# A change to a kernel

A Trainium2 kernel in raw Bass. Each change is traced through the code before it is run; then its result is given, and at the end why.

## The inputs

From the reference program:

~~~python
kernel_name = 'mk_gps_d2_gnn_r16_9e2c30'
~~~

The reference program's inputs, by name, type and shape:

~~~text
x: float32 [3125, 256]
src: int32 [100000]
dst: int32 [100000]
L0_gnn_Wq: float32 [2, 256, 256]
L0_gnn_Wk: float32 [2, 256, 256]
L0_gnn_Wv: float32 [2, 256, 256]
L0_gnn_Wo: float32 [2, 256, 256]
L0_gnn_ln_g: float32 [2, 256]
L0_gnn_ln_b: float32 [2, 256]
L0_gnn_w1: float32 [256, 1024]
L0_gnn_b1: float32 [1024]
L0_gnn_w2: float32 [1024, 256]
L0_gnn_b2: float32 [256]
L0_mix_w_qkv: float32 [768, 256, 5]
L0_mix_bn_gamma: float32 [768]
L0_mix_bn_beta: float32 [768]
L0_mix_w_dw: float32 [768, 1, 5]
L0_mix_w_pw: float32 [768, 32, 1]
L0_mix_w_res: float32 [256, 512, 1]
L0_mix_b_res: float32 [256]
L0_ffn_attention_mask: float32 [8, 1, 1, 256]
L0_ffn_wr: float32 [256, 1]
L0_ffn_br: float32 [1]
L0_ffn_w1: float32 [256, 1024]
L0_ffn_b1: float32 [1024]
L0_ffn_w2: float32 [1024, 256]
L0_ffn_b2: float32 [256]
L1_gnn_W: float32 [256, 256]
L1_mix_Wq: float32 [4, 256, 256]
L1_mix_Wk: float32 [4, 256, 256]
L1_mix_Wv: float32 [4, 256, 256]
L1_mix_Wo: float32 [4, 256, 256]
L1_mix_bo: float32 [4, 256]
L1_mix_ln1_g: float32 [4, 256]
L1_mix_ln1_b: float32 [4, 256]
L1_mix_W1: float32 [4, 256, 1024]
L1_mix_b1: float32 [4, 1024]
L1_mix_W2: float32 [4, 1024, 256]
L1_mix_b2: float32 [4, 256]
L1_mix_ln2_g: float32 [4, 256]
L1_mix_ln2_b: float32 [4, 256]
L1_ffn_W_gat: float32 [256, 16]
L1_ffn_att_src: float32 [4, 4]
L1_ffn_att_dst: float32 [4, 4]
L1_ffn_b_gat: float32 [16]
L1_ffn_ln_gamma: float32 [16]
L1_ffn_ln_beta: float32 [16]
L1_ffn_W1: float32 [4, 256, 512]
L1_ffn_b1: float32 [4, 512]
L1_ffn_W2: float32 [4, 512, 256]
L1_ffn_b2: float32 [4, 256]
L1_ffn_edge_index: int32 [2, 65536]
~~~

## The kernel

This version passes the check below. Parts that the changes do not touch are left out, as marked.

~~~python
from contextlib import ExitStack, contextmanager
import math
import numpy as np
import concourse.bass as bass
from concourse import mybir
F32 = mybir.dt.float32
I32 = mybir.dt.int32
BF16 = mybir.dt.bfloat16
ALU = mybir.AluOpType
ACT = mybir.ActivationFunctionType
AX = mybir.AxisListType.X
N, D, E = 3125, 256, 100000
P = 125
NT = N // P
ET = E // P
NV = 832
HEADS, DK = 8, 32
ROW = 2 * D
WIDE = HEADS * (DK + 1) + 1
GG = 4
GROUPS = NV // GG
BIG = 1.0e30
SLOTS = 4
# ... lines 24 to 29 stand in the diff
E2 = 65536
MAXNORM = float(np.float32(1.0) - np.float32(1e-5))
ATANH_MAX = 0.5 * math.log((1.0 + MAXNORM) / (1.0 - MAXNORM))
class Names:
    pass
class Fetch:
    def __init__(self, nc, name):
        self.sem, self.due = nc.alloc_semaphore("fetched_" + name), 0
    def start(self, eng, pairs):
        for dst, dram in pairs:
            eng.dma_start(dst, dram, allow_slow_non_contiguous=True).then_inc(self.sem, 16)
# ... lines 41 to 43 left out
def fetching(*sets):
    def side(block, s):
        @block.sync
        def _(sp):
            for fetch, pairs in sets:
                fetch.start(sp, pairs)
    return side
def together(*sides):
    def side(block, s):
        for one in sides:
            one(block, s)
    return side
# ... lines 56 to 71 left out
def before(eng, sem, t, unit=1, more=0, light=False):
    (eng.wait_ge if light else hold_on(eng))(sem, (t + 1) * unit + more)
def this(eng, sem, t, unit=1, more=0, light=False):
    (eng.wait_ge if light else hold_on(eng))(sem, (t + 2) * unit + more)
def landed(eng, sem, t, unit, light=False):
    (eng.wait_ge if light else hold_on(eng))(sem, (t + 1) * unit)
class Steps:
    def __init__(self, eng, sem, t=None, per=0):
        self.eng, self.sem, self.t, self.per, self.n = eng, sem, t, per, 0
# ... lines 81 to 119 left out
    g.ones = sb("ones", [128, 128])
# ... lines 121 to 126 left out
    g.w1 = sb("w1", [128, 2048])
    g.w2 = sb("w2", [128, 2048])
    g.vec = sb("vec", [128, 64])
    g.brow = sb("brow", [1, 256])
    g.stage = sb("stage", [P, 512])
    g.ht = sb("ht", [128, MIX])
    g.h1 = sb("h1", [128, 2 * MIX])
    g.o = sb("o", [P, MIX])
    g.ps = ctx.enter_context(nc.psum_tensor("ps", [128, 8, 512], F32))
# ... lines 136 to 138 left out
    g.mlp_w, g.proj_w, g.out_w, g.conv_w, g.small_a, g.small_b = (
        Fetch(nc, n) for n in ("mlp", "proj", "out", "conv", "small_a", "small_b"))
# ... lines 141 to 185 left out
    last = v(1000, 8, 100)
# ... lines 187 to 328 left out
                V.tensor_copy(g.relv[:, out], b[:, 256:256 + VP]).then_inc(s["kept"], 1)
# ... lines 330 to 348 left out
            low.totals(nc.tensor, s["summed"])
# ... lines 350 to 360 left out
    for n, row in enumerate((g.pe_steer, g.act_steer)):
# ... lines 362 to 365 left out
def layernorm(nc, g, x, out, gamma=None, beta=None, side=None):
    O3 = None if out is None else out.rearrange("p (t n) -> p t n", t=NT)
    mean, var, rstd, shift = (g.stat[:, k * NT:(k + 1) * NT] for k in range(4))
# ... lines 369 to 372 left out
    half = 15
    with phase(nc, g, "step", "counted", "var_ready", "std_ready", "ready", "scaled", "loaded", "side_a", "side_b") as (block, s):
# ... lines 375 to 378 left out
            def _(sp):
                sp.dma_start(g.o[:, 0:D], gamma.partition_broadcast(P)).then_inc(s["loaded"], 16)
                sp.dma_start(g.o[:, D:2 * D], beta.partition_broadcast(P)).then_inc(s["loaded"], 16)
# ... lines 382 to 397 left out
            V.scalar_tensor_tensor(shift, mean, -1.0, rstd, ALU.mult, ALU.mult).then_inc(s["ready"], 1)
# ... lines 399 to 412 left out
        def _(act):
# ... lines 414 to 418 left out
            with act.Fori(0, (NT - half) // 5) as i:
                for n in range(5):
                    t = i * 5 + (half + n)
                    nc.scalar.activation(col(out, t, D), col(x, t, D), ACT.Identity, bias=col(shift, t),
                                         scale=col(rstd, t)).then_inc(s["scaled"], 1)
def laps(eng, n, unrolled):
    if unrolled:
        yield from range(n)
    else:
# ... lines 428 to 434 stand in the diff
    stage_ = [g.stage[:, u * C:(u + 1) * C] for u in range(2)]
    hT_ = [g.ht[:, u * nk * P:(u + 1) * nk * P].rearrange("p (k r) -> p k r", r=P) for u in range(2)]
    psT_ = [g.ps[:, u, 0:nk * P].rearrange("p (k r) -> p k r", r=P) for u in range(2)]
    h1 = g.h1[:, 0:8 * P].rearrange("p (j r) -> p j r", r=P)
    def up(j):
        return g.ps[:, 2 + j // half, (j % half) * P:(j % half + 1) * P]
    unroll = unroll or weave
    def all_here(eng):
        if loads:
            eng.wait_ge(s["loaded"], 16 * len(loads))
        for fetch in ready:
            fetch.wait(eng)
    with phase(nc, g, "loaded", "staged", "turned", "fetched", "up_a", "up_b", "act_a", "act_b", "down",
# ... lines 448 to 451 left out
        def _(sp):
            for dst, dram in loads:
                sp.dma_start(dst, dram, allow_slow_non_contiguous=True).then_inc(s["loaded"], 16)
            if tables:
                n = 16 * len(tables)
                written = (s["written_a"], s["written_b"])
                for q in written:
                    sp.sem_inc(q, n)
                def put(t, u):
# ... lines 461 to 470 stand in the diff
        def _(act):
# ... lines 472 to 480 left out
            def round_(t, u, ahead):
# ... lines 482 to 484 left out
                if hidden:
                    for j in range(nj):
                        if j % half == 0:
# ... lines 488 to 494 stand in the diff
            stage(1, 1)
            if hidden:
                all_here(act)
            for i in laps(act, NT // 2 - 1, unroll):
# ... lines 499 to 504 left out
        def _(pe):
# ... lines 506 to 508 left out
            pe.sem_inc(s["down"], 1)
# ... lines 510 to 514 left out
            def round_(t, u, last):
                hT = hT_[u]
                this(pe, s["fetched"], t)
# ... lines 518 to 524 stand in the diff
                            if weave:
                                weave.sum_pair(t, 1 if j == nj - 1 else 0)
                if not last:
                    turn(t + 1, 1 - u)
                lhs = [h1[:, j, :] for j in range(nj)] if hidden else [hT[:, k, :] for k in range(nk)]
                for wt, ps in outs:
                    for m, left in enumerate(lhs):
                        if hidden and m % half == 0:
# ... lines 533 to 539 stand in the diff
            turn(0, 0)
            all_here(pe)
            for i in laps(pe, NT // 2, unroll):
# ... lines 543 to 577 left out
class Scatter:
    BATCH = 8
    def __init__(self, nc, rows, places, values):
        self.nc, self.rows, self.places, self.values = nc, rows.rearrange("(n o) -> n o", o=1), places, values
# ... lines 582 to 587 left out
    def send(self, pool, first, count):
        B = self.BATCH
# ... lines 590 to 598 left out
    def beside(self, count):
        first = self.take(count)
        def side(block, s):
            @block.gpsimd
            def _(pool):
                self.send(pool, first, count)
        return side
# ... lines 606 to 608 left out
class Ranking:
    def __init__(self, nc, g, at, buckets, windows):
# ... lines 611 to 620 left out
        self.count, self.first, self.through = (g.view(at + 128 + 64 * n, 64) for n in range(3))
        self.size, self.size_i, self.end, self.low = (g.view(at + 320 + 32 * n, 32) for n in range(4))
        self.floor = g.view(at + 448, 1)
        self.ran, self.marked, self.added = (nc.alloc_semaphore(f"{n}_{buckets}") for n in ("ran", "marked", "added"))
# ... lines 625 to 685 left out
        self.blank = g.view(33000 + 6 * EC, TILES).bitcast(I32)
# ... lines 687 to 690 left out
        for raw, row in ((self.raw_d, 1), (self.raw_s, 0)):
# ... lines 692 to 723 left out
class RankByHigh(Ranking):
    def __init__(self, nc, g, d, scatter):
# ... lines 726 to 728 left out
        self.counts, self.summed, self.steps = (nc.alloc_semaphore(f"high_{n}") for n in ("counts", "summed", "steps"))
        with phase(nc, g, "loaded", "tri", "step") as (block, s):
            @block.sync
            def _(sp):
                scatter.all_landed(sp)
                sp.dma_start(self.packed, d.by_low.rearrange("(p c) -> p c", p=128)).then_inc(s["loaded"], 16)
            @block.gpsimd
            def _(pool):
                self.triangle(pool, s["tri"])
            @block.vector
            def _(dve):
                V = nc.vector
                step = Steps(dve, s["step"])
                dve.wait_ge(s["loaded"], 16)
                step(V.tensor_scalar(high_i, self.packed, 18, None, ALU.logical_shift_right))
                step(V.tensor_copy(self.key, high_i))
# ... lines 745 to 779 left out
def add_into(ps, dst, coef, width=D):
    def finish(V, t, u):
        return V.scalar_tensor_tensor(col(dst, t, width), ps[u], col(coef, t), col(dst, t, width), ALU.mult, ALU.add)
    return finish
def mm_weights(buf, n):
    return lambda k: buf[:, k * n:(k + 1) * n]
# ... lines 786 to 789 left out
def copy_into(ps, dst, rows=None):
    def finish(V, t, u):
        return V.tensor_copy(rows[u] if dst is None else col(dst, t, D), ps[u])
    return finish
def big_weights(g, w1, w2):
    H = w1.shape[1]
    return [(w3(g.w1, 2, H), split_k(w1, 2)), (w3(g.w2, H // 128, D), split_k(w2, H // 128))]
def small_weights(g, b1, b2):
    return [(g.vec[:, 0:b1.shape[0] // 128], b1.rearrange("(j p) -> p j", p=128)), (g.brow[:, :], b2.rearrange("(a n) -> a n", a=1))]
def proj_weights(buf, ws):
    return [(w3(buf[:, 512 * n:512 * (n + 1)], 2, D), split_k(w, 2)) for n, w in enumerate(ws)]
# ... lines 801 to 811 stand in the diff
    step(V.tensor_scalar(out, out, limit, 1.0, ALU.mult, ALU.min))
def mix(nc, g, xn, x, w_qkv, gamma, beta, w_dw, w_pw, w_res, b_res, scatter, next_weights):
# ... lines 814 to 821 left out
        def _(act):
            nc.scalar.activation(g.b2, xn, ACT.Square).then_inc(s["squared"], 1)
            act.wait_ge(s["summed"], 1)
            nc.scalar.activation(nq, n2, ACT.Sqrt).then_inc(s["rooted"], 1)
            act.wait_ge(s["ready"], 1)
            nc.scalar.activation(za, n2, ACT.Ln, bias=1.0, scale=1.0)
            nc.scalar.activation(zb, n2, ACT.Ln, bias=1.0, scale=-1.0).then_inc(s["logged"], 1)
# ... lines 829 to 833 left out
            V.tensor_reduce(n2, S3, AX, ALU.add).then_inc(s["summed"], 1)
# ... lines 835 to 837 left out
            V.tensor_scalar(n2, nq, MAXNORM, None, ALU.min).then_inc(s["ready"], 1)
# ... lines 839 to 843 left out
    psA = g.ps[:, 2, 0:4 * P].rearrange("p (j r) -> p j r", r=P)
# ... lines 845 to 850 left out
        def _(act):
            act.sem_inc(s["staged"], 1)
            with act.Fori(0, NT) as t:
                before(act, s["turned"], t)
                nc.scalar.activation(g.stage[:, 0:D], col(xn, t, D), ACT.Copy, scale=col(s1, t)).then_inc(s["staged"], 1)
# ... lines 856 to 876 left out
            dve.sem_inc(s["kept"], 1)
# ... lines 878 to 883 left out
                nc.vector.tensor_copy(H3[:, 4:6, bass.ds(t * P, P)], psB).then_inc(s["kept"], 1)
# ... lines 885 to 891 left out
        def _(sp):
            for a, b in ((gb, gamma), (bb, beta), (dw, w_dw[2])):
                sp.dma_start(a, b.rearrange("(j p) -> p j", p=128), allow_slow_non_contiguous=True).then_inc(s["loaded"], 16)
            sp.dma_start(brw, b_res.partition_broadcast(P)).then_inc(s["loaded"], 16)
            sp.dma_start(w3(g.w2, 4, D), split_k(w_res, 4)).then_inc(s["loaded"], 16)
            sp.wait_ge(s["zeroed"], 1)
            for q in range(4):
                sp.dma_start(BD[32 * q:32 * q + 32, :, 32 * q:32 * q + 32], w_pw[q]).then_inc(s["placed"], 16)
# ... lines 900 to 929 left out
            V.tensor_tensor(sh, bb, sh, ALU.subtract).then_inc(s["ready"], 1)
    FT = g.b2
    psC = [g.ps[0:P, 4 * u:4 * u + 3, :].rearrange("p b n -> p (b n)") for u in range(2)]
    psO = [g.ps[:, 4 * u + 3, 0:4 * P].rearrange("p (k r) -> p k r", r=P) for u in range(2)]
    psF = [g.ps[0:P, 4 * u + 3, 0:D] for u in range(2)]
    with ExitStack() as ctx:
        small = g.cat[0:P, 2 * MIX:2 * MIX + 64]
# ... lines 937 to 1056 left out
                    V.scalar_tensor_tensor(col(FT, t, D), psF[u], nn[u][:, 8:9], brw, ALU.mult, ALU.add).then_inc(s["kept"], 1)
# ... lines 1058 to 1072 left out
        def _(act):
            nc.scalar.activation(sq, FT, ACT.Square).then_inc(s["squared"], 1)
            act.wait_ge(s["summed"], 1)
            nc.scalar.activation(nq, n2, ACT.Sqrt).then_inc(s["rooted"], 1)
            act.wait_ge(s["rooted"], 1)
            nc.scalar.activation(za, nq, ACT.Tanh).then_inc(s["tanhed"], 1)
# ... lines 1079 to 1083 left out
            V.tensor_reduce(n2, sq.rearrange("p (t n) -> p t n", t=NT), AX, ALU.add).then_inc(s["summed"], 1)
# ... lines 1085 to 1094 left out
        def _(dve):
            program(nc.vector, Steps(dve, s["step"]))
def graph_attention_layer(nc, g, d, Wo, gam, bet, upcoming, scatter=None):
    ps = [[g.ps[0:P, 2 + m + 3 * u, 0:D] for u in range(2)] for m in range(3)]
    wts = [g.w1[:, 0:512], g.w1[:, 512:1024], g.w1[:, 1024:1536]]
    rows = [g.h1[0:P, u * ROW:(u + 1) * ROW] for u in range(2)]
# ... lines 1101 to 1127 left out
    tile_pass(nc, g, g.h, 2, [(mm_weights(wts[m], D), ps[m]) for m in range(3)], [], split, tables=[(d.kv, rows)], side=side,
              ready=[g.proj_w])
# ... lines 1130 to 1135 left out
        def _(sp):
            g.out_w.start(sp, [(w3(g.h1, 2, D), split_k(Wo, 2))])
            for n, back in enumerate(g.h_back):
                sp.dma_start(g.h[:, n * 5 * D:(n + 1) * 5 * D], d.h_kept[:, n * 5 * D:(n + 1) * 5 * D]).then_inc(back, 16)
            for fetch, pairs in upcoming:
                fetch.start(sp, pairs)
        if first:
            @block.scalar
            def _(act):
                act.wait_ge(s["counted"], 1)
                nc.scalar.activation(g.coef[:, 2 * NT:3 * NT], g.coef[:, NT:2 * NT], ACT.Sqrt).then_inc(s["rooted"], 1)
# ... lines 1147 to 1163 left out
        def _(pool):
            nc.gpsimd.dma_start(g.x, d.x_kept).then_inc(s["side_b"], 16)
            pool.wait_ge(s["side_b"], 16)
    down = [g.ps[0:P, 4 + u, 0:D] for u in range(2)]
    add = add_into(down, g.h, g.unit)
    def finish(V, t, u):
# ... lines 1170 to 1172 left out
    tile_pass(nc, g, g.agg, 2, [(mm_weights(g.h1, D), down)], [], finish, side=None if first else x_back, ready=[g.out_w], unroll=True)
    layernorm(nc, g, g.h, g.h, gam, bet)
def edge_attention(nc, g, d):
    RG, LAG, VB = 10, 6, 16
    NB = NV // VB
    SG = VB // GG
    SCALE = 1.0 / math.sqrt(DK)
    ring = [g.view(k * GG * ROW if k < 6 else 29290 + (k - 6) * GG * ROW, GG * ROW, P).rearrange("p (j c) -> p j c", c=ROW)
            for k in range(RG)]
    ohT = [w[0:P, 1000 * n:1000 * (n + 1)].bitcast(BF16) for w in (g.w1, g.w2) for n in range(2)]
    pr = [g.stage[:, 0:2 * D], g.ht[0:P, 0:2 * D]]
# ... lines 1184 to 1190 stand in the diff
    oh = [g.o[:, 0:GG * P], cat[0:P, 0:GG * P]]
    xT, top, low = (cat[:, 500 + P * n:500 + P * (n + 1)] for n in range(3))
    link = [cat[:, 875 + 126 * n:875 + 126 * (n + 1)] for n in range(2)]
    conn = [cat[0:HEADS, 1127 + 32 * n:1127 + 32 * (n + 1)] for n in range(2)]
# ... lines 1195 to 1202 left out
    zeros = cat[0:P, 1312:1448].bitcast(BF16)
    def heads(m):
# ... lines 1205 to 1212 stand in the diff
    psA = g.ps[0:P, 7, 196:324]
# ... lines 1214 to 1220 stand in the diff
        @block.gpsimd
        def _(pool):
            for k in range(GROUPS):
                if k >= RG:
                    pool.wait_ge(s["weighed"], k - RG + 1)
                for j in range(GG):
                    v = k * GG + j
                    nc.gpsimd.indirect_dma_start(ring[k % RG][:, j, :], None, d.kv,
                                                 bass.IndirectOffsetOnAxis(g.srcv[:, v:v + 1], 0)).then_inc(got[k % RG], 16)
# ... lines 1230 to 1244 left out
        def _(dve):
# ... lines 1246 to 1273 left out
            def hot(k):
                if k >= 2:
                    dve.wait_ge(s["summed"], 1 + GG * (k - 1))
                wide = [P, GG, P]
                V.tensor_tensor(oh[k % 2].rearrange("p (j n) -> p j n", j=GG), g.iota[0:P, 0:P].unsqueeze(1).to_broadcast(wide),
                                g.relv[:, k * GG:(k + 1) * GG].unsqueeze(2).to_broadcast(wide), ALU.is_equal).then_inc(s["hot"], 1)
            def weigh(k):
                b, at = k // SG, (k % SG) * GG * HEADS
# ... lines 1282 to 1288 stand in the diff
            def local_ends(b):
# ... lines 1290 to 1308 left out
            def shift(b):
# ... lines 1310 to 1316 left out
                V.tensor_tensor(low, xT, top, ALU.subtract).then_inc(s["shifted"], 1)
# ... lines 1318 to 1349 left out
        def _(pe):
# ... lines 1351 to 1354 left out
            def pick(k):
# ... lines 1356 to 1360 left out
                for n in range(2):
                    if k:
                        pe.wait_ge(s["multiplied"], 2 * k + n - 1)
                    for j in range(2):
                        e = ((k % SG) * GG + 2 * n + j) * P
                        for m, q in enumerate(g.q_pieces):
                            ins = nc.tensor.matmul(psQ[n][:, j * D:(j + 1) * D], ohT[b % 4][:, e:e + P], q[:, bass.ds(at[2 * n + j], D)],
                                                   start=(m == 0), stop=(m == 2))
                    ins.then_inc(s["picked"], 1)
# ... lines 1370 to 1376 stand in the diff
                nc.tensor.matmul(psC, g.own_head, ends.rearrange("p n j -> p (n j)"), start=True, stop=True).then_inc(s["crossed"], 1)
# ... lines 1378 to 1380 left out
            def turn_back(b):
                pe.wait_ge(s["shifted"], b + 1)
# ... lines 1383 to 1388 stand in the diff
                _, at = nc.values_load_multi_w_load_instructions(
                    g.pe_steer[:, k * 2 * GG:k * 2 * GG + GG], engines=[nc.tensor.engine], min_val=0, max_val=(SLOTS - 1) * 512,
                    skip_runtime_bounds_check_because="a bank number masked to SLOTS, times 512")
                pe.wait_ge(s["weighed"], k + 1)
                pe.wait_ge(s["z_kept"], k + 1)
                pe.wait_ge(s["hot"], k + 1)
# ... lines 1395 to 1400 left out
            for k in range(GROUPS + LAG):
                b, n = k // SG, k % SG
                chained = 1 <= b <= NB
# ... lines 1404 to 1417 left out
        def _(act):
            act.sem_inc(s["evicted"], 2)
            def keep_x(b):
                act.wait_ge(s["turned"], b + 1)
                if b:
                    act.wait_ge(s["shifted"], b)
# ... lines 1424 to 1437 stand in the diff
                    skip_runtime_bounds_check_because="a bank number masked to SLOTS, times 512")
                _, home = nc.values_load_multi_w_load_instructions(
# ... lines 1440 to 1444 left out
                for j in range(GG):
                    v = k * GG + j
                    act.wait_ge(s["evicted"], v + 2)
                    act.wait_ge(s["summed"], v + 1)
                    nc.scalar.copy(flat[0:P, bass.ds(clean[j], WIDE)], zeros[:, 0:WIDE]).then_inc(s["zeroed"], 1)
# ... lines 1450 to 1459 stand in the diff
                chained = 1 <= b <= NB
# ... lines 1461 to 1469 stand in the diff
                    keep_z(k - LAG + 1)
            act.wait_ge(s["evicted"], NV + 2)
            act.wait_ge(s["summed"], NV + 1)
            nc.scalar.copy(g.sums_all[:, NT * WIDE:(NT + 1) * WIDE], g.ps[0:P, (NT - 1) % SLOTS, 0:WIDE]).then_inc(s["last"], 1)
            act.wait_ge(s["last"], 1)
def routed_ffn(nc, g, a, d, scatter):
    xn, x = g.h, g.x
    layernorm(nc, g, x, xn, side=together(scatter.beside(12), fetching(
        (g.mlp_w, big_weights(g, a["L0_ffn_w1"], a["L0_ffn_w2"])), (g.small_b, small_weights(g, a["L0_ffn_b1"], a["L0_ffn_b2"])))))
# ... lines 1479 to 1482 left out
    at = [19200]
# ... lines 1484 to 1492 left out
    marks, through, zeros, tri = take(2 * NT), take(NT), take(NT), take(P)
# ... lines 1494 to 1496 left out
        def _(pool):
            nc.gpsimd.affine_select(out=tri, in_=g.ones[0:P, 0:P], compare_op=ALU.is_gt, fill=0.0, base=0, pattern=[[1, P]],
                                    channel_multiplier=-1).then_inc(s["tri"], 1)
        scatter.beside(40)(block, s)
        @block.sync
        def _(sp):
            sp.dma_start(wr, a["L0_ffn_wr"].rearrange("n o -> (n o)").partition_broadcast(P)).then_inc(s["loaded"], 16)
            sp.dma_start(br, a["L0_ffn_br"].partition_broadcast(P)).then_inc(s["loaded"], 16)
        @block.tensor
        def _(pe):
            for n in range(8):
                pe.wait_ge(s["counted"], n + 1)
                nc.tensor.matmul(g.ps[0:P, n % 2, 0:16], g.ones[0:P, 0:P], count, start=True, stop=True).then_inc(s["summed"], 1)
            pe.wait_ge(s["marked"], 1)
            pe.wait_ge(s["tri"], 1)
            nc.tensor.matmul(g.ps[0:P, 2, 0:2 * NT], g.ones[0:P, 0:P], marks, start=True, stop=True)
            nc.tensor.matmul(g.ps[0:P, 3, 0:NT], tri, marks[:, NT:2 * NT], start=True, stop=True).then_inc(s["placed"], 1)
# ... lines 1514 to 1563 left out
        side=together(scatter.beside(164), fetching((g.conv_w, [(w3(g.cat[:, 0:512], 2, D), split_k(a["L1_gnn_W"], 2))]),
                                                    (g.proj_w, mixer_proj(g, a, 0)))))
# ... lines 1566 to 1575 left out
    layernorm(nc, g, g.x, g.h, side=together(scatter.beside(12), before_layer(g, a, 0)))
    ps = [g.ps[0:P, 4 + u, 0:D] for u in range(2)]
# ... lines 1578 to 1584 left out
        def _(pool):
            nc.gpsimd.dma_start(d.x_kept, g.x).then_inc(s["side_b"], 16)
            scatter.send(pool, first, 52)
            pool.wait_ge(s["side_b"], 16)
# ... lines 1589 to 1596 left out
    tile_pass(nc, g, g.h, 2, [(mm_weights(g.cat, D), ps)], [], to_table, ready=[g.conv_w],
              tables=[(d.pieces, pieces)], side=side)
    return Convolution(nc, g, d, scatter)
class Convolution:
    RG = 3
    def __init__(self, nc, g, d, scatter):
# ... lines 1603 to 1605 left out
        self.rows = [g.view(32000 + n * W // 2, W // 2, P).bitcast(BF16) for n in range(self.RG * GG)]
        self.oh = [g.cat[0:P, 256 * n:256 * n + 250].bitcast(BF16) for n in range(2)]
        self.bank = [g.ps[0:P, 6 + n, :] for n in range(2)]
        self.got = [nc.alloc_semaphore(f"conv_got{n}") for n in range(self.RG)]
        self.hot, self.summed, self.added, self.back = (nc.alloc_semaphore(f"conv_{n}") for n in ("hot", "summed", "added", "back"))
# ... lines 1611 to 1613 left out
        def _(dve):
            self.nc.vector.memset(self.acc, 0.0)
            self.one_hots(0)
            self.one_hots(1)
# ... lines 1618 to 1622 left out
    def beside(self, pairs, places=0, last=False):
# ... lines 1624 to 1654 left out
            def _(sp):
                self.scatter.all_landed(sp)
# ... lines 1657 to 1672 left out
        self.home = None
# ... lines 1674 to 1700 left out
        _, home = nc.values_load_multi_w_load_instructions(
            g.act_steer[:, k * 2 * GG + GG + 2 * (q % 2):k * 2 * GG + GG + 2 * (q % 2) + 2], engines=[dve.engine], min_val=0,
            max_val=(NT - 1) * D, skip_runtime_bounds_check_because="a window clamped below NT, times 256")
# ... lines 1704 to 1714 left out
    side = conv.beside(0, places=2)
    layernorm(nc, g, y, None, side=together(side, before_layer(g, a, l)) if l else side)
    ps = [[g.ps[0:P, 2 + 2 * u + m // 2, (m % 2) * D:(m % 2 + 1) * D] for u in range(2)] for m in range(3)]
# ... lines 1718 to 1723 left out
    tile_pass(nc, g, y, 2, [(mm_weights(wts[m], D), ps[m]) for m in range(3)], [], keep, affine=aff,
              scale=g.stat[:, 2 * NT:3 * NT], shift=g.stat[:, 3 * NT:4 * NT], side=conv.beside(NT), weave=conv.woven(1),
              ready=[g.proj_w, g.small_a])
    S = float(DK) ** -0.25
# ... lines 1728 to 1735 left out
        conv.beside(0, places=SOFT)(block, s)
# ... lines 1737 to 1756 left out
        def _(pe):
            pe.wait_ge(s["kcol"], 1)
            for c in range(2):
                ins = nc.tensor.transpose(g.ps[:, 0, c * P:(c + 1) * P], kcol[:, c * 128:(c + 1) * 128], g.ident[0:P, 0:P])
            ins.then_inc(s["kturn"], 1)
            pe.wait_ge(s["kmax"], 1)
            for c in range(2):
                ins = nc.tensor.matmul(g.ps[0:P, 1, c * 128:(c + 1) * 128], g.ones[:, 0:P], bd[:, c, :], start=True, stop=True)
            ins.then_inc(s["krow"], 1)
        @block.scalar
        def _(act):
            act.wait_ge(s["qsub"], 1)
            nc.scalar.activation(q, q, ACT.Exp, scale=S).then_inc(s["qexp"], 1)
            act.wait_ge(s["ksub"], 1)
            nc.scalar.activation(k, k, ACT.Exp, scale=S).then_inc(s["kexp"], 1)
            act.wait_ge(s["kexp"], 1)
# ... lines 1773 to 1777 left out
        conv.beside(0, places=CTX)(block, s)
# ... lines 1779 to 1814 left out
            V.tensor_tensor(ctxT, g.ps[:, 2:4, 0:128], rk, ALU.mult).then_inc(s["ready"], 1)
            dve.wait_ge(s["fused"], 1)
            step(V.tensor_copy(wctx.rearrange("p (c n) -> p c n", c=2), g.ps[:, 0:2, 0:D]))
    down = [g.ps[0:P, 4 + u, 0:D] for u in range(2)]
    tile_pass(nc, g, q, 2, [(mm_weights(wctx, D), down)], [], add_into(down, y, g.unit), bias=True, side=conv.beside(NT),
              weave=conv.woven(1), ready=[g.small_a])
# ... lines 1821 to 1870 left out
            def _(pool):
                nc.gpsimd.memset(seq_i[0:HEADS4, 0:1], 0)
                nc.gpsimd.memset(blk[:, 512:640], PAD).then_inc(s["blank"], 1)
# ... lines 1874 to 1942 left out
class Lookup:
    B = 16
    NB = TILES // B
    LAG = 3
    def __init__(self, nc, g, d, edges, ad):
        self.nc, self.g, self.d, self.edges, self.ad = nc, g, d, edges, ad
        self.raw = [g.view(21400 + 1024 * n, 1024).bitcast(BF16) for n in range(2)]
        self.oh = [g.view(23460 + 1024 * n, 1024).bitcast(BF16) for n in range(2)]
        self.bank = [g.ps[:, 6 + n, 0:self.B * HEADS4] for n in range(2)]
# ... lines 1952 to 1982 stand in the diff
            V.wait_ge(self.looked, b - 1)
        V.tensor_scalar(self.oh[b % 2], self.raw[b % 2], self.g.lane[:, :], None, ALU.is_equal).then_inc(self.hot, 1)
    def keep(self, V, b):
        V.wait_ge(self.looked, b + 1)
        V.tensor_copy(self.edges.rows[:, b * self.B:(b + 1) * self.B, 20:24],
                      self.bank[b % 2].rearrange("p (t h) -> p t h", h=HEADS4)).then_inc(self.kept, 1)
# ... lines 1989 to 2000 left out
    def sum_pair(self, t, place):
# ... lines 2002 to 2007 left out
        if first % self.B == 0:
            pe.wait_ge(self.hot, b + 1)
            if b >= 2:
                pe.wait_ge(self.kept, b - 1)
# ... lines 2012 to 2014 left out
        for j in range(2):
            m = (first + j) % self.B
            for n in range(3):
                ins = pe.matmul(self.bank[b % 2][:, m * HEADS4:(m + 1) * HEADS4], self.oh[b % 2][:, m * 128:(m + 1) * 128],
                                self.ad[n][:, bass.ds(at[j], HEADS4)], start=(n == 0), stop=(n == 2))
# ... lines 2020 to 2026 stand in the diff
    CS, LONG = E.CS, E.STEPS_
# ... lines 2028 to 2036 left out
    with phase(nc, g, "ordered", "turned", "step", "put", "rowed", "carried", "turned_back") as (block, s):
        @block.vector
# ... lines 2039 to 2046 stand in the diff
            dve.wait_ge(s["turned"], 1)
            for n in range(2):
# ... lines 2049 to 2054 left out
                V.tensor_copy(ends[:, 1:2], (own if n else fwd)[:, tail:tail + 1]).then_inc(s["put"], 1)
# ... lines 2056 to 2084 left out
    with phase(nc, g, "turned", "step", "shifted", "expd") as (block, s):
        @block.tensor
        def _(pe):
            for k in range(CS):
                ins = nc.tensor.transpose(flat[:, k * 128:(k + 1) * 128], own[:, k * 128:(k + 1) * 128], g.ident[:, :])
            ins.then_inc(s["turned"], 1)
        @block.vector
        def _(dve):
# ... lines 2093 to 2095 left out
            last = E.ends.rearrange("p (c k) -> p c k", c=CHUNKS)
# ... lines 2097 to 2114 left out
        def _(act):
            act.wait_ge(s["shifted"], 1)
            nc.scalar.activation(E.rows[:, :, 16:20], fwd.rearrange("p (t h) -> p t h", h=HEADS4), ACT.Exp).then_inc(s["expd"], 1)
            act.wait_ge(s["expd"], 1)
def edge_totals(nc, g, d, E, total, x_back, third, back):
# ... lines 2120 to 2131 left out
        def _(act):
            for k in range(NC):
                rows = E.rows[:, k * CH:(k + 1) * CH, :]
                if k >= 2:
                    act.wait_ge(s["summed"], k - 1)
                nc.scalar.copy(pieces[k % 2][:, :, 0, :], rows).then_inc(s["high"], 1)
                act.wait_ge(s["rest"], k + 1)
                nc.scalar.copy(pieces[k % 2][:, :, 1, :], rows).then_inc(s["mid"], 1)
# ... lines 2140 to 2194 left out
    with phase(nc, g, "step", "shifted", "expd") as (block, s):
# ... lines 2196 to 2227 left out
        def _(act):
            act.wait_ge(s["shifted"], 1)
            nc.scalar.activation(both, both, ACT.Exp).then_inc(s["expd"], 1)
# ... lines 2231 to 2240 stand in the diff
    pieces = [g.cat[:, 1144 + 50 * n:1194 + 50 * n].bitcast(BF16) for n in range(3)]
# ... lines 2242 to 2246 left out
        def _(pool):
            nc.gpsimd.dma_start(d.x_kept, x).then_inc(s["side_b"], 16)
            pool.wait_ge(s["side_b"], 16)
# ... lines 2250 to 2292 left out
    look = Lookup(nc, g, d, edges, pieces)
# ... lines 2294 to 2301 stand in the diff
    node.table, node.ad = T3, A3
    total, third = g.view(25760, NT * D, P), g.view(32160, NT * D, P)
    back = nc.alloc_semaphore("rows_back")
# ... lines 2305 to 2313 left out
    with phase(nc, g, "loaded", "lowset", "step", "var", "std", "shifted", "expd") as (block, s):
        @block.sync
        def _(sp):
            for n, b in enumerate((a["L1_ffn_b_gat"], a["L1_ffn_ln_gamma"], a["L1_ffn_ln_beta"])):
                sp.dma_start(par[:, 16 * n:16 * n + 16], b.partition_broadcast(P)).then_inc(s["loaded"], 16)
        @block.gpsimd
        def _(pool):
            nc.gpsimd.memset(lower, 0.0).then_inc(s["lowset"], 1)
            pool.wait_ge(s["lowset"], 1)
            for n in range(1, EX):
                nc.gpsimd.memset(lower[:, n * EX:n * EX + n], 1.0).then_inc(s["lowset"], 1)
        @block.scalar
        def _(act):
            act.wait_ge(s["var"], 1)
            nc.scalar.activation(q1, v1, ACT.Sqrt, bias=g.eps[0:P, :], scale=1.0 / 16).then_inc(s["std"], 1)
            act.wait_ge(s["shifted"], 1)
            nc.scalar.activation(ex, scr, ACT.Exp).then_inc(s["expd"], 1)
        @block.vector
        def _(dve):
# ... lines 2333 to 2362 left out
            for i in range(EX):
                me = sc3[:, :, i:i + 1].to_broadcast([P, NT, EX])
                gt, eq = c3[:, :, 0:4], c3[:, :, 4:8]
# ... lines 2366 to 2382 left out
        def _(sp):
            for n in range(NT // TS):
                sp.wait_ge(s["mixed"], EX * TS * (n + 1))
                sp.dma_start(out[n * TS * P:(n + 1) * TS * P, :].rearrange("(t p) n -> p t n", p=P),
                             total[:, n * TS * D:(n + 1) * TS * D].rearrange("p (t n) -> p t n", t=TS)).then_inc(s["written"], 16)
            sp.wait_ge(s["written"], 16 * (NT // TS))
# ... lines 2389 to 2467 left out
~~~

## The check

Each version is built for the chip and then run in the instruction-level simulator with its race detector on. The run must end, and the outputs must be finite and agree with the reference within bounds. A version can fail by a data race, a semaphore race, a deadlock, NaN or inf, wrong values, a read of memory that it has not written, or a refusal by the build. The simulator fills memory that was never written with NaN and refuses most reads of bytes that still belong to an earlier tile.

## Change 1, to the kernel above

~~~diff
--- before.py
+++ after.py
@@ -24,6 +24,7 @@
 EC = 65536 // 128
 LOWS, HIGHS, WINDOWS, LAST = 64, 49, 25, 3135
 TILES, CHUNKS, PAD = 544, 32, 4095 << 12
+FILLED = 537
 HEADS4, EX4 = 4, 4
 SOFT, CTX, INMLP = 36, 18, 0
 MIX = 768
@@ -428,7 +429,8 @@
         with eng.Fori(0, n) as i:
             yield i
 def tile_pass(nc, g, src, nk, outs, loads, finish, scale=None, shift=None, affine=None, hidden=None, bias=False, tables=None,
-              row=None, side=None, weave=None, ready=(), unroll=False):
+              row=None, side=None, weave=None, ready=(), unroll=False, home=None, after_put=None):
+    home = home or g
     C = nk * 128
     nj = hidden[0] // 128 if hidden else 0
     half = nj // 2
@@ -461,10 +463,15 @@
                     this(sp, s["stored"], t)
                     for dram, rows in tables:
                         sp.dma_start(dram[bass.ds(t * P, P), :], rows[u]).then_inc(written[u], 16)
-                with sp.Fori(0, NT // 2) as i:
-                    put(i * 2, 0)
-                    put(i * 2 + 1, 1)
-                put(NT - 1, 0)
+                if after_put:
+                    for t in range(NT):
+                        put(t, t % 2)
+                        after_put(sp, t)
+                else:
+                    with sp.Fori(0, NT // 2) as i:
+                        put(i * 2, 0)
+                        put(i * 2 + 1, 1)
+                    put(NT - 1, 0)
                 sp.wait_ge(written[0], n * (NT // 2 + 2))
                 sp.wait_ge(written[1], n * (NT // 2 + 1))
         @block.scalar
@@ -488,7 +495,7 @@
                             this(act, s["up_b"] if j else s["up_a"], t)
                             if not j:
                                 before(act, s["down"], t)
-                        ins = nc.scalar.activation(h1[:, j, :], up(j), hidden[1], bias=g.vec[:, j:j + 1])
+                        ins = nc.scalar.activation(h1[:, j, :], up(j), hidden[1], bias=home.vec[:, j:j + 1])
                         if j % half == half - 1:
                             ins.then_inc(s["act_b"] if j == nj - 1 else s["act_a"], 1)
             stage(0, 0)
@@ -518,7 +525,7 @@
                 if hidden:
                     for j in range(nj):
                         for k in range(nk):
-                            ins = nc.tensor.matmul(up(j), g.w1[:, k * hidden[0] + j * 128:k * hidden[0] + (j + 1) * 128],
+                            ins = nc.tensor.matmul(up(j), home.w1[:, k * hidden[0] + j * 128:k * hidden[0] + (j + 1) * 128],
                                                    hT[:, k, :], start=(k == 0), stop=(k == nk - 1))
                         if j % half == half - 1:
                             ins.then_inc(s["up_b"] if j == nj - 1 else s["up_a"], 1)
@@ -533,7 +540,7 @@
                             this(pe, s["act_b"] if m else s["act_a"], t)
                         ins = nc.tensor.matmul(ps[u], left, wt(m), start=(m == 0), stop=(m == len(lhs) - 1 and not bias))
                     if bias:
-                        ins = nc.tensor.matmul(ps[u], g.ones[0:1, 0:P], g.brow[0:1, :], start=False, stop=True)
+                        ins = nc.tensor.matmul(ps[u], g.ones[0:1, 0:P], home.brow[0:1, :], start=False, stop=True)
                 ins.then_inc(s["down"], 1)
                 if weave:
                     weave.sum_pair(t, 2)
@@ -801,11 +808,12 @@
 def per_row(g, gamma, beta):
     return [(g.vec[:, 32 + 2 * n:34 + 2 * n], v.rearrange("(k p) -> p k", p=128)) for n, v in enumerate((gamma, beta))]
 def mlp(nc, g, src, H, func, dst, coef, loads=(), ready=(), affine=None, scale=None, shift=None, side=None, weave=None, tables=None,
-        rows=None):
+        rows=None, home=None, after_put=None):
+    home = home or g
     down = [g.ps[0:P, 4 + u, 0:D] for u in range(2)]
     finish = copy_into(down, dst, rows) if coef is None else add_into(down, dst, coef)
-    tile_pass(nc, g, src, 2, [(mm_weights(g.w2, D), down)], loads, finish, scale=scale, shift=shift, hidden=(H, func), bias=True,
-              affine=affine, tables=tables, side=side, weave=weave, ready=ready)
+    tile_pass(nc, g, src, 2, [(mm_weights(home.w2, D), down)], loads, finish, scale=scale, shift=shift, hidden=(H, func), bias=True,
+              affine=affine, tables=tables, side=side, weave=weave, ready=ready, home=home, after_put=after_put)
 def norm_factor(V, step, out, sumsq_root, limit):
     step(V.tensor_scalar(sumsq_root, sumsq_root, 1e-15, None, ALU.max))
     step(V.reciprocal(out, sumsq_root))
@@ -1184,7 +1192,8 @@
     ms = [g.view(37610, GG * WIDE, P).rearrange("p (j c) -> p j c", c=WIDE),
           g.h1[0:P, 0:GG * WIDE].rearrange("p (j c) -> p j c", c=WIDE)]
     score = [g.o[:, 500 + 128 * n:628 + 128 * n] for n in range(2)]
-    weight = [g.ht[0:P, 512 + 128 * n:640 + 128 * n] for n in range(2)]
+    weight = g.ps[0:P, 6, 0:128]
+    weight_z = [g.ht[0:P, 512 + 128 * n:640 + 128 * n] for n in range(2)]
     local = g.h1[:, 1060:1060 + 2 * P]
     fwd = g.h1[:, 1310:1310 + P]
     cat = g.cat
@@ -1205,8 +1214,7 @@
         return m[:, :, 0:WIDE - 1].rearrange("p j (h c) -> p j h c", c=DK + 1)
     flat = g.ps.rearrange("p b n -> p (b n)")
     psQ = [g.ps[0:P, 4 + n, :] for n in range(2)]
-    psO = g.ps[0:P, 6, 0:GG * P]
-    psF = g.ps[0:P, 6, 500:508]
+    psF = g.ps[0:P, 7, 500:508]
     psX = g.ps[:, 7, 0:P]
     psC = g.ps[0:HEADS, 7, 128:160]
     psS = g.ps[:, 7, 160:196]
@@ -1214,7 +1222,7 @@
     eq = [f"got{c}" for c in range(RG)] + [f"rel{c}" for c in range(4)] + [f"linked{c}" for c in range(2)]
     with phase(nc, g, "set", "chain", "one_hot", "picked", "multiplied", "reduced", "turned", "x_kept", "ended", "crossed",
                "carried", "selected", "shifted", "turned_back", "weights", "factors", "rescaled", "weighed", "f_made", "hot", "z_kept", "zeroed",
-               "summed", "evicted", "last", *eq) as (block, s):
+               "summed", "evicted", "last", "weights_z", *eq) as (block, s):
         got = [s[f"got{c}"] for c in range(RG)]
         rel = [s[f"rel{c}"] for c in range(4)]
         linked = [s[f"linked{c}"] for c in range(2)]
@@ -1282,7 +1290,7 @@
                 dve.wait_ge(s["weights"], b + 1)
                 if k >= 2:
                     dve.wait_ge(s["summed"], 1 + GG * (k - 1))
-                a = weight[b % 2][:, at:at + GG * HEADS].rearrange("p (j h) -> p j h", j=GG)
+                a = weight[:, at:at + GG * HEADS].rearrange("p (j h) -> p j h", j=GG)
                 V.tensor_tensor(heads(ms[k % 2])[:, :, :, 0:DK],
                                 ring[k % RG][:, :, D:ROW].rearrange("p j (h c) -> p j h c", c=DK),
                                 a.unsqueeze(3).to_broadcast([P, GG, HEADS, DK]), ALU.mult).then_inc(s["weighed"], 1)
@@ -1370,7 +1378,7 @@
             def turn(b):
                 pe.wait_ge(s["reduced"], 2 * SG * (b + 1))
                 if b:
-                    pe.wait_ge(s["weights"], b)
+                    pe.wait_ge(s["factors"], b)
                 nc.tensor.transpose(psX, score[b % 2], g.ident[0:P, 0:P]).then_inc(s["turned"], 1)
             def cross(b):
                 pe.wait_ge(s["ended"], b + 1)
@@ -1383,6 +1391,7 @@
                 nc.tensor.transpose(psA, low, g.ident[:, :]).then_inc(s["turned_back"], 1)
             def factor_row(b):
                 pe.wait_ge(s["carried"], b + 1)
+                pe.wait_ge(s["shifted"], b + 1)
                 nc.tensor.matmul(psF, g.ones[0:HEADS, 0:P], drops, start=True, stop=True).then_inc(s["f_made"], 1)
             def add_up(k):
                 b = k // SG
@@ -1424,14 +1433,18 @@
                 nc.scalar.copy(xT, psX).then_inc(s["x_kept"], 1)
             def factors(b):
                 act.wait_ge(s["f_made"], b + 1)
+                act.wait_ge(s["turned_back"], b + 1)
                 if b:
                     act.wait_ge(s["rescaled"], b)
                 nc.scalar.activation(factor, psF, ACT.Exp, scale=first_row).then_inc(s["factors"], 1)
             def weights(b):
                 act.wait_ge(s["turned_back"], b + 1)
+                if b:
+                    act.wait_ge(s["weighed"], SG * b)
+                nc.scalar.activation(weight, psA, ACT.Exp, scale=SCALE).then_inc(s["weights"], 1)
                 if b >= 2:
-                    act.wait_ge(s["weighed"], SG * (b - 1))
-                nc.scalar.activation(weight[b % 2], psA, ACT.Exp, scale=SCALE).then_inc(s["weights"], 1)
+                    act.wait_ge(s["z_kept"], SG * (b - 1))
+                nc.scalar.activation(weight_z[b % 2], psA, ACT.Exp, scale=SCALE).then_inc(s["weights_z"], 1)
             def evict(k):
                 _, bank = nc.values_load_multi_w_load_instructions(
                     g.act_steer[:, k * 2 * GG:k * 2 * GG + GG], engines=[nc.scalar.engine], min_val=0, max_val=(SLOTS - 1) * 512,
@@ -1450,10 +1463,10 @@
                     nc.scalar.copy(g.sums_all[:, bass.ds(home[j], WIDE)], flat[0:P, bass.ds(bank[j], WIDE)]).then_inc(s["evicted"], 1)
             def keep_z(k):
                 b, at = k // SG, (k % SG) * GG * HEADS
-                act.wait_ge(s["weights"], b + 1)
+                act.wait_ge(s["weights_z"], b + 1)
                 if k >= 2:
                     act.wait_ge(s["summed"], 1 + GG * (k - 1))
-                a = weight[b % 2][:, at:at + GG * HEADS].rearrange("p (j h) -> p j h", j=GG)
+                a = weight_z[b % 2][:, at:at + GG * HEADS].rearrange("p (j h) -> p j h", j=GG)
                 nc.scalar.copy(heads(ms[k % 2])[:, :, :, DK], a).then_inc(s["z_kept"], 1)
             for k in range(GROUPS + LAG):
                 b, n = k // SG, k % SG
@@ -1461,9 +1474,8 @@
                 if n == 0 and chained:
                     keep_x(b - 1)
                 if n == 1 and chained:
+                    weights(b - 1)
                     factors(b - 1)
-                if n == 1 and chained:
-                    weights(b - 1)
                 if k >= LAG:
                     evict(k - LAG)
                 if LAG - 1 <= k < GROUPS + LAG - 1:
@@ -1952,31 +1964,46 @@
         self.sent, self.fed = 0, 0
         self.got = [nc.alloc_semaphore(f"rows_got{n}") for n in range(EX4)]
         self.came = [nc.alloc_semaphore(f"rel_came{n}") for n in range(2)]
-        self.hot, self.looked, self.kept = (nc.alloc_semaphore(f"look_{n}") for n in ("hot", "looked", "kept"))
+        self.hot, self.looked, self.kept, self.blank = (nc.alloc_semaphore(f"look_{n}") for n in ("hot", "looked", "kept", "blank"))
         self.share = TILES // EX4
         self.place = {"PE": 0, "DVE": 0}
-    def feed(self, pool):
+    def feed(self, eng):
         b = self.fed
         self.fed += 1
         if b >= 2:
-            pool.wait_ge(self.hot, b - 1)
+            eng.wait_ge(self.hot, b - 1)
         n = self.B * 128
-        self.nc.gpsimd.dma_start(self.raw[b % 2], self.d.rel2[b * n:(b + 1) * n].partition_broadcast(128)).then_inc(self.came[b % 2], 16)
-    def beside(self, e):
+        eng.dma_start(self.raw[b % 2], self.d.rel2[b * n:(b + 1) * n].partition_broadcast(128)).then_inc(self.came[b % 2], 16)
+    def rows_of(self, e):
+        return range(e * self.share, min(FILLED, (e + 1) * self.share))
+    def feeds_of(self, e):
         last = 3 * NT * (e + 1)
-        feeds = min(self.NB, (last - 1 - self.LAG) // 8 + 2)
+        return min(self.NB, (last - 1 - self.LAG) // 8 + 2)
+    def feed_after(self, e):
+        def after(sp, t):
+            while self.fed < self.feeds_of(e) and 3 * (NT * e + t) + 2 >= 8 * (self.fed - 3) + self.LAG:
+                self.feed(sp)
+        return after
+    def beside(self, e, stores):
         def side(block, s):
             @block.gpsimd
             def _(pool):
-                todo = feeds - self.fed
-                for n in range(self.share):
-                    if n % 9 == 0 and n // 9 < todo:
-                        self.feed(pool)
-                    t = e * self.share + n
-                    self.nc.gpsimd.indirect_dma_start(self.edges.rows[:, t, 0:20], None, self.d.tab,
-                                                      bass.IndirectOffsetOnAxis(self.edges.src[:, t:t + 1], 0)).then_inc(self.got[e], 16)
-                assert self.fed == feeds
+                nc = self.nc
+                if e == 0:
+                    nc.gpsimd.memset(self.edges.rows[:, FILLED:TILES, 0:20], 0.0).then_inc(self.blank, 1)
+                for t in self.rows_of(e):
+                    nc.gpsimd.indirect_dma_start(self.edges.rows[:, t, 0:20], None, self.d.tab,
+                                                 bass.IndirectOffsetOnAxis(self.edges.src[:, t:t + 1], 0)).then_inc(self.got[e], 16)
+            if not stores:
+                @block.sync
+                def _(sp):
+                    while self.fed < self.feeds_of(e):
+                        self.feed(sp)
         return side
+    def rows_here(self, eng):
+        eng.wait_ge(self.blank, 1)
+        for e, q in enumerate(self.got):
+            eng.wait_ge(q, 16 * len(self.rows_of(e)))
     def compare(self, V, b):
         V.wait_ge(self.came[b % 2], 16 * (b // 2 + 1))
         if b >= 2:
@@ -2020,7 +2047,7 @@
         if first % self.B == self.B - 2:
             ins.then_inc(self.looked, 1)
     def close(self):
-        self.nc.clear_and_free_semaphores(self.got + self.came + [self.hot, self.looked, self.kept])
+        self.nc.clear_and_free_semaphores(self.got + self.came + [self.hot, self.looked, self.kept, self.blank])
         self.nc.all_engine_barrier()
 def edge_weights(nc, g, look):
     E = look.edges
@@ -2039,8 +2066,7 @@
         def _(dve):
             V = nc.vector
             step = Steps(dve, s["step"])
-            for q in look.got:
-                dve.wait_ge(q, 16 * look.share)
+            look.rows_here(dve)
             for k in range(CS):
                 ins = V.tensor_copy(steps4(own)[:, k], R4[:, :, k, 16:20])
             ins.then_inc(s["ordered"], 1)
@@ -2231,10 +2257,19 @@
             act.wait_ge(s["expd"], 1)
     return mine
 def experts(nc, g, a, d, out):
+    H, EX = HEADS4, EX4
     edges = SortedEdges(nc, g, d)
     xn, x = g.h, g.x
-    layernorm(nc, g, x, xn)
-    H, EX = HEADS4, EX4
+    brief = [Names() for _ in range(2)]
+    for u, one in enumerate(brief):
+        one.w1, one.w2, one.vec = g.w1[:, 1024 * u:1024 * (u + 1)], g.w2[:, 1024 * u:1024 * (u + 1)], g.vec[:, 8 * u:8 * (u + 1)]
+        one.brow, one.here = (g.o[0:1, 512:768], g.proj_w) if u else (g.brow[:, :], g.mlp_w)
+    def weights_of(e):
+        one = brief[e % 2]
+        small = [(one.vec[:, 0:4], a["L1_ffn_b1"][e].rearrange("(j p) -> p j", p=128)),
+                 (one.brow, a["L1_ffn_b2"][e].rearrange("(a n) -> a n", a=1))]
+        return fetching((one.here, big_weights(one, a["L1_ffn_W1"][e], a["L1_ffn_W2"][e]) + small))
+    layernorm(nc, g, x, xn, side=weights_of(0))
     hg = g.view(12800, NT * 16, P)
     tab, ad = g.cat[0:P, 0:500], g.cat[0:P, 500:600]
     gate = g.cat[0:P, 1294:1394]
@@ -2294,8 +2329,10 @@
     half = [g.o[:, u * D:(u + 1) * D] for u in range(2)]
     homes = [g.x, g.b2, None, xn]
     for e in range(EX):
-        mlp(nc, g, xn, 512, ACT.Gelu, homes[e], None, big_weights(g, a["L1_ffn_W1"][e], a["L1_ffn_W2"][e])
-            + small_weights(g, a["L1_ffn_b1"][e], a["L1_ffn_b2"][e]), side=look.beside(e), weave=look, tables=None if homes[e] is not None else [(d.y_kept, half)], rows=half)
+        beside = together(weights_of(e + 1), look.beside(e, homes[e] is None)) if e + 1 < EX else look.beside(e, False)
+        mlp(nc, g, xn, 512, ACT.Gelu, homes[e], None, ready=[brief[e % 2].here], side=beside, weave=look,
+            tables=None if homes[e] is not None else [(d.y_kept, half)], rows=half, home=brief[e % 2],
+            after_put=None if homes[e] is not None else look.feed_after(e))
     edge_weights(nc, g, look)
     look.close()
     node = Names()
~~~

### Trace

1. Hunks in order.
 - `FILLED = 537` is added.
 - `tile_pass` gains `home` and `after_put`; the put loop gets an unrolled form; `vec`, `w1` and `brow` come from `home`.
 - `mlp` forwards both and takes `home.w2`.
 - `edge_attention`: `weight` becomes PSUM bank 6, columns 0:128; `weight_z` is the old SBUF pair; `psO` goes; `psF` moves from bank 6 to bank 7, columns 500:508; semaphore `weights_z` is added; waits in `turn`, `factor_row`, `factors`, `weights` and `keep_z` change; `weights` now precedes `factors` on ScalarE.
 - `Lookup`: feeds move from the Pool queue to SP, gathers stop at tile 537, and a memset with `blank` covers the rest.
 - `edge_weights` calls `rows_here`.
 - `experts`: weights are prefetched into halves of `w1` and `w2`, into two 8-column slices of `vec` and into two `brow` homes.

2. Does the unrolled put loop keep the counts? NT = 25, so `put(t, t % 2)` gives 13 stores at u=0 and 12 at u=1. Each queue starts at n = 16, so the totals are 14n and 13n. The final waits are `n * (NT // 2 + 2)` = 14n and `n * (NT // 2 + 1)` = 13n. They agree.

3. Is bank 6 safe? ScalarE writes `weight` for batch b after `weighed >= SG * b`, with SG = 4: b=0 has no wait, b=1 needs 4, b=51 needs 204. `weigh(k)` waits `weights >= b + 1`. So write and reads alternate, and no other printed access is in bank 6. The multiply has one PSUM input (`a`) and one SBUF input (`ring`), and the Trainium skill's PSUM page allows VectorE one tensor input from PSUM. The access is legal.

4. Could the stricter `weighed` wait deadlock? On ScalarE, `weights(b-1)` is at k = 4b+1 and needs 4(b-1) weighs, the last being `weigh(4b-5)`. That needs `weights(b-2)` and `summed >= 1 + 4*(4b-6)`, which is `add_up(4b-7)`. Its `z_kept` needs `keep_z(4b-7)`, run at k = 4b-2, and the eviction of that group is at k = 4b-1. All come earlier on ScalarE. The first new keep, `keep_z(4b-4)`, comes at k = 4b+1, after the write. No cycle shows in printed code.

5. Is `weight_z` overwritten early? `weights_z` for b waits `z_kept >= SG * (b - 1)`: at b=2 that is 4, the keeps of batch 0, which share slot 0. VectorE no longer reads this pair. Closed.

6. Does bank 7 collide? It now holds psX, psC, psS, psA and psF, and the skill's PSUM page says two engines on one bank and quadrant collide even at different columns. `factor_row` writes after `shifted >= b + 1`, hence after VectorE has finished the batch's `top` and `low`; x was kept before that. `factors` waits `f_made` and `turned_back`, so its read does not meet the transpose. `turn(b)` waits `factors >= b`, and `factors(b-1)` follows both weight reads on the FIFO ScalarE queue, so the next psX write follows all three ScalarE reads.

7. One pair remains: `weights(b)` reads psA after `turned_back` alone, while `factor_row(b)` may write psF. If TensorE issues `factor_row` before `turn_back`, the skill's in-order completion of matmuls makes `turned_back` cover psF too. The reverse order would collide. The call lines, 1404 to 1417, are left out. The added `turned_back` wait in `factors` would add nothing in the reverse order. The order of rescale and shift on VectorE is also left out; the chain f_made, turned_back, shifted needs shift first.

8. Are expert weights in range? W1[e] has H = 512: `w3(one.w1, 2, 512)` takes 1024 columns, and `w3(one.w2, 4, 256)` takes 1024. Reads reach `home.w1[:, 512 + 3*128 : 1024]` and `home.w2` block 3, 768:1024. Bias columns 0:4 lie within 8. The second `brow`, `g.o[0:1, 512:768]`, ends exactly at MIX = 768 and misses `half`, which uses 0:512.

9. Does a prefetch overwrite weights in use? Pass e reads half e%2; `weights_of(e+1)` writes the other half, last read in pass e-1, an earlier phase. Semaphores alternate too: mlp_w for 0 and 2, proj_w for 1 and 3, so the `ready` fetch of a pass is never restarted in that pass. TensorE and ScalarE both call `all_here`. For e=0 the load starts in the layernorm; whether the GAT code between (partly left out) uses `g.w1`, `g.w2`, `g.vec` or `g.brow` cannot be seen; its printed buffers are `g.cat` and `g.view` ranges.

10. Do the feeds balance? `feeds_of` gives 10, 20, 29 and min(34, 39) = 34. Feed b waits `hot >= b - 1`, so `compare(b-2)` has read that raw slot before the DMA rewrites it, and `came` alternates by parity. Moving to SP removes nothing that ordered them.

11. Can e=2 hang, with SP blocked in a feed while puts wait? At t=0, fed 20: 152 >= 139, feed; 21: 152 >= 147, feed; 22: 152 < 155, stop. At t=1, 155 >= 155, feed 22, waiting for `compare(20)`. If compare(c) falls near place 8c (its call is left out), that is place 160, tile 53, t=3. SP has issued put(0) and put(1) by then, which free both row slots for finishes 2 and 3. So VectorE can arrive. At t=24, 224 >= 8*(28-3)+3 = 203, so all 29 are issued. The margin holds.

12. Are the rows complete? The 65536 edges fill 512 tiles, and rounding each of the 25 windows up to whole tiles adds less than 25 more, so 537 tiles hold all of them. `rows_of(3)` is 408 to 536, 129 gathers; the wait is 16*129, and 16*136 for the others. The tail 537:544, columns 0:20, is set by the Pool memset, and `rows_here` waits `blank >= 1`. `keep` fills columns 20:24 as before. Zeros in padding are finite and defined.

13. Weighing: every printed count and wait agrees, and no fault is certain. The riskiest new access is psF in bank 7 beside the psA read, ordered by `act.wait_ge(s["turned_back"], b + 1)` and `pe.wait_ge(s["factors"], b)` given the left-out TensorE order. The next risk is the early expert-0 load into `g.w1`. The forecast is a pass; if not, a bank conflict is the likeliest failure.

Verdict before the run: it passes the check (chance of passing: 75 in 100).

### Result

The version passed the check. It also gave the right result on a Trainium2 chip.

## Why change 1 passed

A near version failed with a data race:

~~~text
PsumBankConflict: PSUM bank conflict (core 0): Activation READ(ps) and the earlier DVE READ(ps) both use PSUM bank 6, partitions 0-31, and nothing orders them: the earlier instruction is DVE instruction #1134 and engine Activation is only synchronized with DVE instructions through #1127.
Prior Instruction I-7424 : DVE TensorTensor wait:S[weights_10]>=1 out=[dt.float32@arena_set+37610:[[39104, 125], [265, 4], [33, 8], [1, 32]]] in=[dt.float32@arena_set+256:[[39104, 125], [512, 4], [1, 256]], dt.float32@ps_set+3072:[[4096, 125], [1, 32], [0, 32]]] op=AluOpType.mult  update:S[weighed_10]++1
[cut]
~~~

From that version to this one (the hunks that bear on the fault; 5 others are left out):

~~~diff
--- before.py
+++ after.py
@@ -1188,5 +1193,6 @@
           g.h1[0:P, 0:GG * WIDE].rearrange("p (j c) -> p j c", c=WIDE)]
     score = [g.o[:, 500 + 128 * n:628 + 128 * n] for n in range(2)]
-    weight = [g.ps[0:P, 6, 128 * n:128 * (n + 1)] for n in range(2)]
+    weight = g.ps[0:P, 6, 0:128]
+    weight_z = [g.ht[0:P, 512 + 128 * n:640 + 128 * n] for n in range(2)]
     local = g.h1[:, 1060:1060 + 2 * P]
     fwd = g.h1[:, 1310:1310 + P]
@@ -1209,5 +1215,5 @@
     flat = g.ps.rearrange("p b n -> p (b n)")
     psQ = [g.ps[0:P, 4 + n, :] for n in range(2)]
-    psF = g.ps[0:P, 6, 500:508]
+    psF = g.ps[0:P, 7, 500:508]
     psX = g.ps[:, 7, 0:P]
     psC = g.ps[0:HEADS, 7, 128:160]
@@ -1217,5 +1223,5 @@
     with phase(nc, g, "set", "chain", "one_hot", "picked", "multiplied", "reduced", "turned", "x_kept", "ended", "crossed",
                "carried", "selected", "shifted", "turned_back", "weights", "factors", "rescaled", "weighed", "f_made", "hot", "z_kept", "zeroed",
-               "summed", "evicted", "last", *eq) as (block, s):
+               "summed", "evicted", "last", "weights_z", *eq) as (block, s):
         got = [s[f"got{c}"] for c in range(RG)]
         rel = [s[f"rel{c}"] for c in range(4)]
@@ -1285,5 +1291,5 @@
                 if k >= 2:
                     dve.wait_ge(s["summed"], 1 + GG * (k - 1))
-                a = weight[b % 2][:, at:at + GG * HEADS].rearrange("p (j h) -> p j h", j=GG)
+                a = weight[:, at:at + GG * HEADS].rearrange("p (j h) -> p j h", j=GG)
                 V.tensor_tensor(heads(ms[k % 2])[:, :, :, 0:DK],
                                 ring[k % RG][:, :, D:ROW].rearrange("p j (h c) -> p j h c", c=DK),
@@ -1373,5 +1379,5 @@
                 pe.wait_ge(s["reduced"], 2 * SG * (b + 1))
                 if b:
-                    pe.wait_ge(s["weights"], b)
+                    pe.wait_ge(s["factors"], b)
                 nc.tensor.transpose(psX, score[b % 2], g.ident[0:P, 0:P]).then_inc(s["turned"], 1)
             def cross(b):
@@ -1386,4 +1392,5 @@
             def factor_row(b):
                 pe.wait_ge(s["carried"], b + 1)
+                pe.wait_ge(s["shifted"], b + 1)
                 nc.tensor.matmul(psF, g.ones[0:HEADS, 0:P], drops, start=True, stop=True).then_inc(s["f_made"], 1)
             def add_up(k):
@@ -1427,4 +1434,5 @@
             def factors(b):
                 act.wait_ge(s["f_made"], b + 1)
+                act.wait_ge(s["turned_back"], b + 1)
                 if b:
                     act.wait_ge(s["rescaled"], b)
@@ -1432,7 +1440,10 @@
             def weights(b):
                 act.wait_ge(s["turned_back"], b + 1)
+                if b:
+                    act.wait_ge(s["weighed"], SG * b)
+                nc.scalar.activation(weight, psA, ACT.Exp, scale=SCALE).then_inc(s["weights"], 1)
                 if b >= 2:
-                    act.wait_ge(s["weighed"], SG * (b - 1))
-                nc.scalar.activation(weight[b % 2], psA, ACT.Exp, scale=SCALE).then_inc(s["weights"], 1)
+                    act.wait_ge(s["z_kept"], SG * (b - 1))
+                nc.scalar.activation(weight_z[b % 2], psA, ACT.Exp, scale=SCALE).then_inc(s["weights_z"], 1)
             def evict(k):
                 _, bank = nc.values_load_multi_w_load_instructions(
@@ -1453,8 +1464,8 @@
             def keep_z(k):
                 b, at = k // SG, (k % SG) * GG * HEADS
-                act.wait_ge(s["weights"], b + 1)
+                act.wait_ge(s["weights_z"], b + 1)
                 if k >= 2:
                     act.wait_ge(s["summed"], 1 + GG * (k - 1))
-                a = weight[b % 2][:, at:at + GG * HEADS].rearrange("p (j h) -> p j h", j=GG)
+                a = weight_z[b % 2][:, at:at + GG * HEADS].rearrange("p (j h) -> p j h", j=GG)
                 nc.scalar.copy(heads(ms[k % 2])[:, :, :, DK], a).then_inc(s["z_kept"], 1)
             for k in range(GROUPS + LAG):
@@ -1464,7 +1475,6 @@
                     keep_x(b - 1)
                 if n == 1 and chained:
+                    weights(b - 1)
                     factors(b - 1)
-                if n == 1 and chained:
-                    weights(b - 1)
                 if k >= LAG:
                     evict(k - LAG)
~~~

The riskiest place is PSUM bank 6, where ScalarE now writes the edge weights that VectorE reads. Two lines keep it right. `act.wait_ge(s["weighed"], SG * b)` in `weights` holds the write for batch b until every `weigh` of the batch before has read the bank. `weight_z` gives `keep_z` an SBUF copy, so ScalarE does not read bank 6 for it, and `psF` has moved to bank 7.

The near version kept two weight slots and `psF` in bank 6. Its message names a VectorE TensorTensor that reads `ps_set+3072`, the start of bank 6, and raises `weighed_10`, against a later ScalarE read of the same bank, partitions 0-31. Its wait `weights_10>=1` and its ring slot at offset 256 make it `weigh(0)`. On ScalarE `factors(0)` stood before `weights(0)` there, and `factors(1)` came after `keep_z(2)`, whose `summed` wait already covers `weigh(0)`; so the later read is `keep_z`'s copy, which waited for `weights` but not for the `weighed` of its own group.

The rule is in the message and on the skill's PSUM page: two engines in one bank and quadrant conflict, reads against reads included, at any columns. In bank 7, `pe.wait_ge(s["shifted"], b + 1)`, `pe.wait_ge(s["factors"], b)` and the `turned_back` wait in `factors` order the moved `psF`, given the TensorE call order, which is left out and on which the `psA` reads in `weights` rest.

The trace in hindsight. The forecast was right. Step 3 decided it, with step 6 for bank 7: bank 6 has one writer and one reader, which alternate through `weights` and `weighed`. Step 4 gives "`keep_z(4b-7)`, run at k = 4b-2"; keep_z(k - LAG + 1) with LAG = 6 puts it at k = 4b-2, so that holds, and its eviction at 4b-1 too. Step 10's counts recompute to 10, 20, 29 and 34, and step 12's to 129 and 136 gathers. Steps 7, 9 and 11 rested on left-out lines: the order of TensorE calls, the use of `g.w1` between the prefetch and the experts, and the place of `compare`. The pass settles these three for the simulator, and the right result on the chip agrees.

To carry over. When an operand moves into PSUM, list every engine that touches that bank, reads included and at any columns, and check that a semaphore orders each pair of engines, as `weighed` does here.
